# A change to a kernel

A Trainium2 kernel in raw Bass. Each change is traced through the code before it is run; then its result is given, and at the end why.

## The inputs

The reference program's inputs, by name, type and shape:

~~~text
L0_attn_x: float32 [1, 2048, 128]
L0_attn_Wq: float32 [128, 128]
L0_attn_bq: float32 [128]
L0_attn_Wk: float32 [128, 128]
L0_attn_Wv: float32 [128, 128]
L0_attn_bv: float32 [128]
L0_attn_Wo: float32 [128, 128]
L0_attn_bo: float32 [128]
L0_attn_lna_w: float32 [128]
L0_attn_lnb_w: float32 [128]
L0_attn_lnc_w: float32 [8]
L0_attn_lnd_w: float32 [8]
L0_attn_lq_w: float32 [8, 8]
L0_attn_lq_b: float32 [8]
L0_attn_lk_w: float32 [8, 8]
L0_attn_lk_b: float32 [8]
L0_attn_lv_w: float32 [8, 8]
L0_attn_lv_b: float32 [8]
L0_attn_threshold: float32 []
L0_attn_temp_base: float32 []
L0_attn_factor: float32 []
L0_ffn_router_w: float32 [8, 128]
L0_ffn_w_fc: float32 [8, 128, 512]
L0_ffn_b_fc: float32 [8, 512]
L0_ffn_w_proj: float32 [8, 512, 128]
L0_ffn_b_proj: float32 [8, 128]
L0_c: float32 [1, 128]
L0_wmod: float32 [128, 768]
L1_attn_W_in: float32 [64, 128]
L1_attn_W_out: float32 [128, 64]
L1_attn_log_decay: float32 [32]
L1_attn_frequencies: float32 [32]
L1_ffn_Wr: float32 [128, 8]
L1_ffn_br: float32 [8]
L1_ffn_ln_g: float32 [128]
L1_ffn_ln_b: float32 [128]
L1_ffn_W1: float32 [8, 128, 512]
L1_ffn_b1: float32 [8, 512]
L1_ffn_W2: float32 [8, 512, 128]
L1_ffn_b2: float32 [8, 128]
L1_c: float32 [1, 128]
L1_wmod: float32 [128, 768]
~~~

## The kernel

This version passes the check below. Parts that the changes do not touch are left out, as marked.

~~~python
from contextlib import ExitStack
import numpy as np
import concourse.bass as bass
from concourse import mybir
F32 = mybir.dt.float32
BF16 = mybir.dt.bfloat16
I32 = mybir.dt.int32
U32 = mybir.dt.uint32
ALU = mybir.AluOpType
ACT = mybir.ActivationFunctionType
AX = mybir.AxisListType
P = 128
# ... lines 13 to 15 left out
HEADS, HD = 16, 8
# ... lines 17 to 25 left out
WINDOWS = [W0, _up(W0), _up(_up(W0))]
WMIN = _down(_down(W0))
NA = -(-WINDOWS[2] // P)
NATT = NA * P
NWMAX = WINDOWS[2]
NPROBS = 8
NPOW = N.bit_length()
MASKED = -1e30
# ... lines 34 to 38 left out
RSQRT_C = 1.875 * RSQRT_S
QK_SCALE = float(HD ** -0.25)
ROUNDER = 1.5 * 2.0 ** 23
def tiles_bound(rows):
    return (rows + NE * (P - 1)) // P
GROUPS = {"far": (NA, NT, 2), "near": (0, NA, 2)}
T0 = tiles_bound(2 * N)
TFULL = (2 * (N - NATT) - NE * (P - 1) + P - 1) // P
TMIXED = 2 * (N - NATT) // P + NE
T1 = tiles_bound(N)
TMAX = 48
CHUNKS = {"far": [(a, min(a + 4, NT)) for a in range(NA, NT, 4)], "near": [(0, NA)]}
ARRIVAL = CHUNKS["far"] + CHUNKS["near"]
BANKS = [[3, 4, 5, 6], [7, 8, 9, 10], [11, 12, 13, 14], [15, 0, 1, 2]]
SLOT_OF = {j: 4 * b + i for b, tiles in enumerate(BANKS) for i, j in enumerate(tiles)}
STEPS = [(0, 3), (3, 7), (7, 11), (11, 15), (15, 16)]
BATCHES = [(0, 7), (7, 16)]
BATCH_OF = [0, 0, 1, 1, 1]
LAST = (11, 16)
SPARE = NE * NT
RING = 4
ROW0 = D + 2
ROW1 = 2 * ROW0
REST = D + 2
# ... lines 63 to 68 stand in the diff
SLOT = 8
STK = 64
OROW = 32
OW = 2 * HD + 1
Q_FIRST = {0: 1, 1: 4, 2: 6}
K_FIRST = {0: 1, 1: 2, 2: 3}
Q_COPIES = [(1, 2), (1, 3), (4, 5)]
K_COPIES = [(1, 4), (2, 5), (1, 6)]
ROW_C0, ROW_C1, ROW_BQ, ROW_BV, ROW_LNA, ROW_LNB, ROW_G, ROW_B, ROW_ROUTER = 0, 1, 2, 3, 4, 5, 6, 7, 8
NROW = ROW_ROUTER + NE
SA, CA, GA, SB, CB, GB = range(6)
TWO_PI = 2 * np.pi
TP1 = 6.28125
TP2 = float(np.float32(round((TWO_PI - TP1) * 2 ** 21) / 2 ** 21))
TP3 = float(np.float32(TWO_PI - TP1 - TP2))
def build_adaln(nc, A, out, rows0, rows1, back):
    ctx = ExitStack()
    with ctx:
        def sb(name, shape, dt=F32):
            return ctx.enter_context(nc.sbuf_tensor(name, shape, dt))
        sems = {}
        def sem(name):
            if name not in sems:
                sems[name] = ctx.enter_context(nc.semaphore(name))
            return sems[name]
# ... lines 94 to 111 left out
        before = sb("before", [P, P], BF16)
# ... lines 113 to 129 left out
        wT = sb("wT", [P, 4, D])
        ln = sb("ln", [3 * HD, HD])
        lT = sb("lT", [HD, 3 * HD])
        lmean = sb("lmean", [P, 2])
        pick = sb("pick", [HD, HEADS, HD])
        blockm = sb("blockm", [P, HEADS, HD])
        pick4 = sb("pick4", [HD, 4, OROW])
        block4 = sb("block4", [P, 4, HD])
        omap = sb("omap", [P, 4, OW])
        bias_b = sb("bias_b", [P, 2, P])
        bd = sb("bd", [P, 3, HEADS, HD])
        small = sb("small", [P, 5, HD])
        scal = sb("scal", [P, 3])
        bo_row = sb("bo_row", [P, D])
        br_row = sb("br_row", [P, NE])
        ah = sb("ah", [P, NA, D])
        ahn = sb("ahn", [P, NA, D])
        n2T = sb("n2T", [P, NATT])
        qp = sb("qp", [P, NA * HEADS, HD])
        gl_c = sb("gl_c", [P, NA * HEADS, HD])
        gl_s = sb("gl_s", [P, NA * HEADS, HD])
        gl_m = sb("gl_m", [P, NA * HEADS])
        stack = sb("stack", [P, NA * HEADS, STK], BF16)
        qs = sb("qs", [P, HEADS // 2, NATT], BF16)
# ... lines 154 to 160 stand in the diff
        asum = sb("asum", [P, 1])
        diff = sb("diff", [P, 2])
        flags = sb("flags", [P, 8])
        cw = sb("cw", [P, 3])
        tsc = sb("tsc", [P, 8])
        kidx = sb("kidx", [P, NATT])
        ridx = sb("ridx", [P, NA])
        rowm = sb("rowm", [P, NA])
        lg = sb("lg", [P, NT, NE])
        lg2 = sb("lg2", [P, NT, NE])
        cand = sb("cand", [P, NT, NE])
        first = [sb(f"first{k}", [P, NT, NE]) for k in range(2)]
        top = sb("top", [P, 3, NT])
        gate = sb("gate", [P, 2, NT])
        minus_half = sb("minus_half", [P, NT])
        region_f = sb("region_f", [1, NE])
        region = sb("region", [P, NE], BF16)
        slack = sb("slack", [P, NE])
        srcf = sb("srcf", [P, TMAX])
        src_tile = sb("src_tile", [P, TMAX], I32)
        minus_mean = sb("minus_mean", [P, NT])
        chosen = sb("chosen", [P, NT, NE], BF16)
        e_rank = sb("e_rank", [P, NE])
        tot_f = sb("tot", [P, NE * NT])
# ... lines 185 to 210 left out
        qs_f = qs[:].rearrange("p a n -> p (a n)").bitcast(F32)
# ... lines 212 to 222 left out
        gate_near = stack[:].rearrange("p g s -> p (g s)").bitcast(F32)[:, 0:2 * NA * D].rearrange("p (k j c) -> p k j c", k=2, c=D)
# ... lines 224 to 239 left out
        ps = ctx.enter_context(nc.psum_tensor("ps", [P, 8, 512], F32))
# ... lines 241 to 281 left out
        PAIRS = HEADS // 2
        def blocks(it):
            return -(-WINDOWS[it] // P)
        def units_before(it):
            return sum(PAIRS * blocks(i) for i in range(it))
        def score_bank(it, u):
            return 2 * (u % 3)
        def weight_bank(it, u):
            return 2 * ((u + PAIRS * blocks(it)) % 3)
# ... lines 291 to 307 left out
        def _(sp):
# ... lines 309 to 341 left out
            def first_tiles():
# ... lines 343 to 358 left out
                sp.wait_ge(sem("scattered_odd"), 16 * (n // 2))
                sp.wait_ge(sem("scattered_far"), 16 * (n - n // 2))
# ... lines 361 to 406 left out
        def _(pool):
# ... lines 408 to 415 left out
            pool.affine_select(out=ident[:], in_=ident[:], compare_op=ALU.not_equal, fill=1.0, base=0,
                               pattern=[[-1, P]], channel_multiplier=1).then_inc(sem("ident_set"), 1)
            pool.affine_select(out=pick[:], in_=pick[:], compare_op=ALU.not_equal, fill=1.0, base=0,
                               pattern=[[0, HEADS], [-1, HD]], channel_multiplier=1).then_inc(sem("pick_set"), 1)
            pool.affine_select(out=pick4[:], in_=pick4[:], compare_op=ALU.not_equal, fill=1.0, base=0,
                               pattern=[[0, 4], [-1, OROW]], channel_multiplier=1).then_inc(sem("pick_set"), 1)
            pool.affine_select(out=blockm[:], in_=blockm[:], compare_op=ALU.is_ge, fill=0.0, base=0,
                               pattern=[[-HD, HEADS], [0, HD]], channel_multiplier=1).then_inc(sem("p_block"), 1)
            pool.affine_select(out=block4[:], in_=block4[:], compare_op=ALU.is_ge, fill=0.0, base=0,
                               pattern=[[-OROW, 4], [0, HD]], channel_multiplier=1).then_inc(sem("p_block"), 1)
            pool.wait_ge(sem("p_block"), 2)
            pool.affine_select(out=blockm[:], in_=blockm[:], compare_op=ALU.is_ge, fill=0.0, base=HD - 1,
                               pattern=[[HD, HEADS], [0, HD]], channel_multiplier=-1).then_inc(sem("block_set"), 1)
            pool.affine_select(out=block4[:], in_=block4[:], compare_op=ALU.is_ge, fill=0.0, base=OROW - 1,
                               pattern=[[OROW, 4], [0, HD]], channel_multiplier=-1).then_inc(sem("block_set"), 1)
            pool.affine_select(out=omap[:, :, 0:HD + 1], in_=omap[:, :, 0:HD + 1], compare_op=ALU.not_equal, fill=1.0, base=0,
                               pattern=[[-OROW, 4], [-1, HD + 1]], channel_multiplier=1).then_inc(sem("block_set"), 1)
            pool.memset(stack[:].bitcast(F32), 0.0).then_inc(sem("stack_clear"), 1)
            pool.wait_ge(sem("stack_clear"), 1)
            pool.memset(stack[:, :, 1:2], -1.0).then_inc(sem("stack_clear"), 1)
            pool.memset(vpx[:], 1.0).then_inc(sem("stack_clear"), 1)
            pool.memset(blank[:], 0.0).then_inc(sem("stack_clear"), 1)
            pool.wait_ge(sem("stack_clear"), 4)
            pool.memset(blank[:].bitcast(I32)[:, :, IDX], NOWHERE).then_inc(sem("blank_set"), 1)
# ... lines 440 to 446 stand in the diff
            for k, name in enumerate(("threshold", "factor", "temp_base")):
                load(pool, scal[:, k:k + 1], A["L0_attn_" + name].partition_broadcast(P), "scalars")
            load(pool, bo_row[:], A["L0_attn_bo"].partition_broadcast(P), "scalars")
            load(pool, br_row[:], A["L1_ffn_br"].partition_broadcast(P), "scalars")
            exact = dict(allow_small_or_imprecise_dtypes=True)
            pool.iota(kidx[:], pattern=[[1, NATT]], base=0, channel_multiplier=0, **exact).then_inc(sem("kidx_set"), 1)
            pool.iota(ridx[:], pattern=[[P, NA]], base=0, channel_multiplier=1, **exact).then_inc(sem("kidx_set"), 1)
            for g in GROUPS:
                pool.memset(keep[g][:], 1.0).then_inc(sem("p_fill"), 1)
            pool.wait_ge(sem("p_fill"), 7 + len(GROUPS))
            pool.affine_select(out=before[:], in_=ones[:], compare_op=ALU.is_gt, fill=0.0, base=0,
                               pattern=[[1, P]], channel_multiplier=-1).then_inc(sem("tables_set"), 1)
            for g, (lo, hi, _) in GROUPS.items():
                pool.affine_select(out=keep[g][:], in_=keep[g][:], compare_op=ALU.is_gt, fill=0.0, base=0,
                                   pattern=[[0, NE], [1, hi - lo]], channel_multiplier=0).then_inc(sem("tables_set"), 1)
            pool.iota(e_rank[:], pattern=[[-1, NE]], base=NE, channel_multiplier=0, **exact).then_inc(sem("tables_set"), 1)
            pool.iota(step128[:], pattern=[[P, NT]], base=0, channel_multiplier=0, **exact).then_inc(sem("tables_set"), 1)
            pool.memset(bound_w[:], 1.0).then_inc(sem("tables_set"), 1)
            pool.memset(token_rows[:, :, GATE + 1:ROW1], 0.0).then_inc(sem("places_set"), 1)
            def set_places(lo, hi, base):
                pool.iota(place_of[:, lo:hi], pattern=[[P, hi - lo]], base=base + lo * P, channel_multiplier=1
                          ).then_inc(sem("places_set"), 1)
            set_places(0, NT, 0)
            pool.iota(tidx[:], pattern=[[1, TMAX]], base=0, channel_multiplier=0, **exact).then_inc(sem("tables_set"), 1)
# ... lines 471 to 475 left out
            def then(ins):
                steps[0] += 1
                ins.then_inc(sem("p_step"), 1)
                pool.wait_ge(sem("p_step"), steps[0])
            pool.wait_ge(sem("kidx_set"), 2)
# ... lines 481 to 494 left out
            def send_row(g, l, k, j, odd=False):
                pool.indirect_dma_start(ROWS[l], bass.IndirectOffsetOnAxis(ap=posu[:, k, j:j + 1], axis=0),
                                        token_rows[:, j, 0:WIDTH[l]], None).then_inc(sem("scattered_odd" if odd else "scattered_" + g), 16)
# ... lines 498 to 527 left out
            then(pool.tensor_scalar(ph[:, 2, :], ph[:, 2, :], -ROUNDER, None, ALU.add))
            for part in (TP1, TP2, TP3):
                then(pool.tensor_scalar(ph[:, 4, :], ph[:, 2, :], -part, None, ALU.mult))
                then(pool.tensor_tensor(ph[:, 3, :], ph[:, 1 if part == TP1 else 3, :], ph[:, 4, :], ALU.add))
            lim = 3.1415925
            then(pool.tensor_scalar(ph[:, 4, :], ph[:, 3, :], lim, -lim, ALU.min, ALU.max))
            then(pool.tensor_scalar(ph[:, 5, :], ph[:, 4, :], 0.0, 2.0, ALU.max, ALU.mult))
            then(pool.tensor_tensor(ph[:, 5, :], ph[:, 5, :], ph[:, 4, :], ALU.subtract))
            pool.tensor_scalar(ph[:, 5, :], ph[:, 5, :], -1.0, float(np.pi / 2), ALU.mult, ALU.add).then_inc(sem("angles"), 1)
            pool.wait_ge(sem("mod_made"), 2)
            pool.memset(oT, 0.0).then_inc(sem("oT_clear"), 1)
            pool.wait_ge(sem("oT_clear"), 1)
            then(pool.memset(rotx[0:H, 0:1], 1.0))
            then(pool.memset(rotx[H:P, 0:1], 0.0))
            then(pool.memset(roty[0:H, 0:1], 0.0))
            then(pool.memset(roty[H:P, 0:1], -1.0))
            pool.wait_ge(sem("ks_act"), 4)
            for k, p0 in enumerate((0, STK)):
                pool.memset(ks[p0:p0 + 1, :, WINDOWS[1]:NATT], MASKED).then_inc(sem("ks_masked"), 1)
                pool.wait_ge(sem("ks_masked"), k + 1)
            pool.wait_ge(sem("sines"), 1)
            c_, s_, cc, ss, t_ = ph[:, 7, :], ph[:, 6, :], turn[:, 2, :], turn[:, 3, :], turn[:, 4, :]
            then(pool.tensor_tensor(cc, c_, c_, ALU.mult))
            then(pool.tensor_tensor(ss, s_, s_, ALU.mult))
            then(pool.tensor_tensor(t_, cc, ss, ALU.add))
# ... lines 553 to 561 stand in the diff
                pool.tensor_scalar(tc, X, c, None, ALU.mult)
                then(pool.tensor_scalar(ts, Y, sn, None, ALU.mult))
                then(pool.tensor_tensor(rotx[:, L:2 * L], tc, ts, ALU.subtract))
                pool.tensor_scalar(tc, X, sn, None, ALU.mult)
                then(pool.tensor_scalar(ts, Y, c, None, ALU.mult))
                ins = pool.tensor_tensor(roty[:, L:2 * L], tc, ts, ALU.add)
                if m < NPOW - 3:
                    then(ins)
            ins.then_inc(sem("rotations"), 1)
            ready_to_send("far")
            sent = 0
            for k in range(2):
                if k:
                    pool.wait_ge(sem("scattered_far"), 16 * (sent - sent // 2))
                    pool.wait_ge(sem("scattered_odd"), 16 * (sent // 2))
# ... lines 577 to 582 stand in the diff
                    sent += 1
            for t in range(NEAR_AT):
                send_tile(0, t)
            ready_to_send("near")
            for k in range(2):
                if k:
                    pool.wait_ge(sem("scattered_near"), 16 * NA)
                    set_places(0, NA, N)
                    pool.wait_ge(sem("places_set"), 4)
                for j in range(NA):
                    send_row("near", 0, k, j)
                    send_tile(0, NEAR_AT + NA * k + j)
            for t in range(NEAR_AT + 2 * NA, T0):
                send_tile(0, t)
            pool.wait_ge(sem("scattered_near"), 16 * 2 * NA)
            set_places(0, NT, 0)
            pool.wait_ge(sem("places_set"), 5)
            def root(lo, hi):
                then(pool.tensor_scalar(rstd[:, lo:hi], mv[:, lo:hi, 1], LN_EPS, None, ALU.add))
                return pool.tensor_tensor(rstd[:, lo:hi], rstd[:, lo:hi], minus_half[:, lo:hi], ALU.pow)
            def scales(lo, hi, summed, done, value):
                pool.wait_ge(sem(summed), value)
                then(root(lo, hi))
                then(pool.tensor_tensor(minus_mean[:, lo:hi], mv[:, lo:hi, 0], rstd[:, lo:hi], ALU.mult))
# ... lines 607 to 631 left out
        def _(act):
# ... lines 633 to 635 left out
            act.copy(cols[:], ps[:, 0, 0:NROW]).then_inc(sem("cols_set"), 1)
# ... lines 637 to 641 left out
            act.copy(wT[:, 3, :], ps[:, 1, 3 * D:4 * D]).then_inc(sem("wT_set"), 1)
            m0 = modrow[0][:].rearrange("p a c -> p (a c)")
            act.wait_ge(sem("mod_made"), 1)
            act.copy(m0[:, 256:768], ps[:, 4, :]).then_inc(sem("mod_read"), 1)
            act.copy(modcol[0][:], ps[:, 5, 0:6]).then_inc(sem("mod_read"), 1)
            act.wait_ge(sem("n2"), 1)
            act.copy(m0[:, 0:256], ps[:, 3, 0:256]).then_inc(sem("mod_read"), 1)
# ... lines 649 to 652 left out
            act.copy(mr_f[:, 0:512], ps[:, 1, :]).then_inc(sem("late_read"), 1)
            act.copy(mr_f[:, 512:768], ps[:, 2, 0:256]).then_inc(sem("late_read"), 1)
            act.copy(modcol[1][:], ps[:, 3, 0:6]).then_inc(sem("late_read"), 1)
            act.wait_ge(sem("t_recur"), 1)
            for k, t in enumerate((winT, wox, woy)):
                act.copy(t[:], ps[:, 0, k * D:(k + 1) * D]).then_inc(sem("late_read"), 1)
            act.copy(b_in[:].rearrange("p l e b -> p (l e b)"), ps[:, 0, 3 * D:3 * D + 2 * NE * NB]).then_inc(sem("late_read"), 1)
            def turned(g, bank, n):
                return psb[:, bank, 0:2 * NATT].rearrange("p (a n) -> p a n", a=2)[:, :, 0:n]
            for g in range(4):
                act.wait_ge(sem("kstackT"), g + 1)
                act.copy(ks[:, 2 * g:2 * g + 2, :], turned(g, g, NATT)).then_inc(sem("ks_act"), 1)
            def stack_copy(it, step):
                g, n = step % 4, -(-WINDOWS[it] // P) * P
                act.wait_ge(sem("stackT"), 8 * it + step + 1)
                act.copy(qs[:, 2 * g:2 * g + 2, 0:n], turned(g, 6 + g % 2, n)).then_inc(sem("qs_act"), 1)
            def spread_gate(k, j):
                return act.activation(gate_matrix(k, j), ident[:], ACT.Copy, scale=gate[:, k, j:j + 1])
            def softmax_exp(it):
                nj, nw, U0 = blocks(it), WINDOWS[it], units_before(it)
                def exps(lo, hi):
                    for p in range(lo, hi):
                        if 2 * p >= NPROBS:
                            act.wait_ge(sem("weighed"), 4 * it + (2 * p - NPROBS) // 4 + 1)
                        for j in range(nj):
                            u = nj * p + j
                            b = weight_bank(it, u)
                            act.wait_ge(sem("st_ready"), U0 + u + 1)
                            act.activation(pair_probs[p % (NPROBS // 2)][:, :, j, 0:nw], ps[:, b:b + 2, 0:nw], ACT.Exp
                                           ).then_inc(sem("probs_ready"), 1)
                def take(g):
                    act.wait_ge(sem("weighed"), 4 * it + g + 1)
                    act.wait_ge(sem("oT_clear"), 1)
                    act.copy(oT[:, g, 0:nw], ps[:, 6 + g % 2, 0:nw]).then_inc(sem("o_taken"), 1)
# ... lines 687 to 699 left out
                if it == 2:
                    for k, j in [(0, j) for j in range(NA + 8, NT)] + [(1, j) for j in range(NA, NT)]:
                        ins = spread_gate(k, j)
                    ins.then_inc(sem("gates_spread"), 1)
            def router_near():
                act.wait_ge(sem("turned"), QUADS["near"] + 1)
                act.activation(n2T[:], ps[:, TURN_BANK["near"], 0:NATT], ACT.Identity, scale=modcol[0][:, CB:CB + 1],
                               bias=modcol[0][:, SB:SB + 1]).then_inc(sem("hT"), 1)
            def router_rows(g):
                lo, hi, _ = GROUPS[g]
                for q in range(-(-(hi - lo) // 4)):
                    n = min(4, hi - lo - 4 * q) * P
                    act.wait_ge(sem("turned"), QUADS[g] + q + 1)
                    if q >= 2:
                        act.wait_ge(sem("hT_used"), QUADS[g] + q - 1)
                    act.activation(hTr[:, q % 2, 0:n], ps[:, TURN_BANK[g] + q % 2, 0:n], ACT.Identity, scale=modcol[0][:, CB:CB + 1],
                                   bias=modcol[0][:, SB:SB + 1]).then_inc(sem("hT"), 1)
            def gap_exp(g):
                lo, hi, _ = GROUPS[g]
                act.wait_ge(sem("top_gap"), NTH[g])
                act.activation(top[:, 2, lo:hi], top[:, 2, lo:hi], ACT.Exp).then_inc(sem("gap_exp"), 1)
            for it in range(3):
                if it == 1:
                    router_rows("far")
# ... lines 724 to 729 stand in the diff
                    act.wait_ge(sem("angles"), 1)
                    act.activation(ph[:, 6:8, :], ph[:, 4:6, :], ACT.Sin).then_inc(sem("sines"), 1)
                    act.activation(decay[:, 0:1], fcol[:, 1:2], ACT.Exp, scale=-1.0).then_inc(sem("decay_exp"), 1)
                if it == 2:
                    gap_exp("far")
                for step in (4, 5, 6):
                    stack_copy(it, step)
                softmax_exp(it)
            def normalise(dst, tiles, source, slot, done):
                for j in tiles:
                    at = slot(j)
                    ins = act.activation(dst[:, j, :], source(j), ACT.Identity, scale=rstd[:, at:at + 1], bias=nmr[:, at:at + 1])
                ins.then_inc(sem(done), 1)
            def experts(l):
                T = NTILE[l]
                fn = (ACT.Gelu_apprx_tanh, ACT.Relu)[l]
                sc, bi = ((modcol[0][:, CB:CB + 1], modcol[0][:, SB:SB + 1]),
                          (cols[:, ROW_G:ROW_G + 1], cols[:, ROW_B:ROW_B + 1]))[l]
                def modulate(k, c):
                    t = RING * k + c
                    act.wait_ge(sem("xs_used"), t + 1 + tiles_before(l))
                    if not isinstance(t, int) or t >= 2:
                        act.wait_ge(sem("h_ready"), t - 1 + tiles_before(l))
                    act.activation(xsT[:, c % 2, :], ps[:, 4 + c % 2, 0:P], ACT.Identity, scale=sc, bias=bi
# ... lines 754 to 798 left out
            def keep(lo, hi, o):
                return act.copy(x[:, lo:hi, :], o.rearrange("p (j c) -> p j c", c=D))
            keep(NT - 1, NT, in_bank(NT - 1, NT))
            keep(0, NA, in_bank(0, NA)).then_inc(sem("x_kept"), 1)
            for tiles in BANKS[:3]:
                keep(tiles[0], tiles[0] + 4, in_bank(tiles[0], tiles[0] + 4)).then_inc(sem("x_kept"), 1)
                if tiles is BANKS[0]:
                    act.wait_ge(sem("modes_read"), 4)
                    act.copy(ps[:, 7, 0:1], decay[:, 1:2]).then_inc(sem("row_placed"), 1)
# ... lines 808 to 854 left out
            act.copy(ps[:, 6, 0:D], modrow[1][:, GB, :]).then_inc(sem("row_placed"), 1)
            experts(1)
        @block.tensor
        def _(pe):
# ... lines 859 to 908 left out
            nb = NE * NB
            pe.transpose(ps[:, 0, 3 * D:3 * D + nb], b_inr[:, 0, :], ident[0:nb, 0:nb])
            pe.transpose(ps[:, 0, 3 * D + nb:3 * D + 2 * nb], b_inr[:, 1, :], ident[0:nb, 0:nb]).then_inc(sem("t_recur"), 1)
            pe.wait_ge(sem("late_read"), 7)
            def turn_group(g, bank, nj, name):
                for a in range(2):
                    for j in range(nj):
                        at = j * HEADS + 4 * g + 2 * a
                        mm = pe.transpose(psb[:, bank, a * NATT + j * P:a * NATT + (j + 1) * P],
                                          stack[:, at:at + 2, :].rearrange("p h s -> p (h s)"), identb[:])
                mm.then_inc(sem(name), 1)
            pe.wait_ge(sem("k_stack"), 1)
            for g in range(4):
                turn_group(g, g, NA, "kstackT")
            def attend(it):
                nj, nw = -(-WINDOWS[it] // P), WINDOWS[it]
                U0, G0, C0 = units_before(it), 4 * it, 7 * it
                units = PAIRS * nj
                def turn(g):
                    turn_group(g, 6 + g % 2, nj, "stackT")
                def half(t, h):
                    return t[STK * (h % 2):STK * (h % 2) + STK, h // 2, :]
                def score(h, j, bank):
                    return pe.matmul(ps[:, bank, 0:nw], half(qs, h)[:, j * P:(j + 1) * P], half(ks, h)[:, 0:nw], start=True, stop=True)
# ... lines 933 to 945 stand in the diff
                def scores_t(lo, hi):
# ... lines 947 to 953 stand in the diff
                            pe.wait_ge(sem("qs_act"), C0 + 4 + p // 2)
                        score_t(2 * p, j, weight_bank(it, u))
                        score_t(2 * p + 1, j, weight_bank(it, u) + 1).then_inc(sem("st_ready"), 1)
                def weigh_one(g, q, jk):
                    h = 4 * g + q
                    return pe.matmul(ps[OROW * q:OROW * q + HD + 1, 6 + g % 2, 0:nw], vpx[:, jk, h, :], probs[h % NPROBS][:, jk, 0:nw],
                                     start=(jk == 0), stop=(jk == nj - 1))
                def weigh_four(g, jk):
                    if jk == 0:
                        if g < 2:
                            pe.wait_ge(sem("qs_act"), C0 + 6 + g)
                        else:
                            pe.wait_ge(sem("o_taken"), G0 + g - 1)
                        if it == 1 and g == 1:
                            pe.wait_ge(sem("counts_read"), 1)
                    pe.wait_ge(sem("probs_ready"), U0 + nj * (2 * g + 1) + jk + 1)
                    for q in range(4):
                        mm = weigh_one(g, q, jk)
                    if jk == nj - 1:
                        mm.then_inc(sem("weighed"), 1)
                def turn_out(g):
                    pe.wait_ge(sem("o_taken"), G0 + g + 1)
                    for j in range(nj):
                        mm = pe.matmul(ps[:, j, 4 * OW * g:4 * OW * (g + 1)], oT[:, g, j * P:(j + 1) * P],
                                       omap[:].rearrange("p h c -> p (h c)"), start=True, stop=True)
                    return mm
                pe.wait_ge(sem("q_stack"), it + 1)
# ... lines 981 to 985 left out
                pe.wait_ge(sem("qs_first"), it + 1)
# ... lines 987 to 989 left out
                else:
                    pe.wait_ge(sem("ks_set"), 2 * it - 1)
# ... lines 992 to 1000 left out
                if it:
                    pe.wait_ge(sem("ks_set"), 2 * it)
# ... lines 1003 to 1011 left out
                for g in range(3):
                    for jk in range(nj):
                        ahead = nj * (2 * g + 1) + 4 + 2 * jk
                        scores_t(done, min(ahead, units))
                        done = min(ahead, units)
# ... lines 1017 to 1019 left out
                scores_t(done, units)
# ... lines 1021 to 1023 left out
                pe.wait_ge(sem("probs_ready"), U0 + units - 1)
# ... lines 1025 to 1029 left out
            def router_far():
# ... lines 1031 to 1033 left out
                def turn(q):
# ... lines 1035 to 1038 left out
                    mm.then_inc(sem("turned"), 1)
# ... lines 1040 to 1048 left out
            def near_turned():
# ... lines 1050 to 1052 left out
                mm.then_inc(sem("turned"), 1)
# ... lines 1054 to 1222 left out
            def logits(b, c):
                lo, hi = BATCHES[b]
                first, last = STEPS[c]
                if first == lo:
                    pe.matmul(ps[:, 0, 0:(hi - lo) * NE], ones[0:1, :], br_row[0:1, :].unsqueeze(1).to_broadcast([1, hi - lo, NE]),
# ... lines 1228 to 1233 left out
            def picked(j, n):
                return chosen[:, j, :].unsqueeze(1).to_broadcast([P, n, NE])
            def regions(b):
                lo, hi = BATCHES[b]
                pe.matmul(ranks(b), onesb[:], region[:].unsqueeze(1).to_broadcast([P, hi - lo, NE]), start=True, stop=False)
# ... lines 1239 to 1285 left out
        def _(v):
            steps = [0]
            def then(ins):
                steps[0] += 1
                ins.then_inc(sem("v_step"), 1)
                v.wait_ge(sem("v_step"), steps[0])
# ... lines 1292 to 1325 left out
            def rowwise(ap, n):
                return ap.unsqueeze(1).to_broadcast([P, n, D])
# ... lines 1328 to 1335 left out
            then(v.tensor_reduce(lmean[0:HD, :], qk, AX.X, ALU.add))
            v.scalar_tensor_tensor(out=qk, in0=lmean[0:HD, :].unsqueeze(2).to_broadcast([HD, 2, HD]), scalar=-1.0 / HD, in1=qk,
# ... lines 1338 to 1352 left out
            for k in range(3):
                v.tensor_tensor(bd[:, k, :, :], blockm[:], ps[:, 2, k * HD:(k + 1) * HD].unsqueeze(1).to_broadcast([P, HEADS, HD]), ALU.mult)
            signal(v.scalar_tensor_tensor(out=omap[:, :, HD + 1:OW], in0=ps[:, 2, 3 * HD:4 * HD].unsqueeze(1).to_broadcast([P, 4, HD]), scalar=1.0 / QK_SCALE,
                                            in1=block4[:], op0=ALU.mult, op1=ALU.mult), "bd_set", 1)
            v.wait_ge(sem("ld_small"), 16 * 5)
            then(v.tensor_reduce(lmean[:], small[:, 0:2, :], AX.X, ALU.add))
            then(v.scalar_tensor_tensor(out=small[:, 0:2, :], in0=lmean[:].unsqueeze(2).to_broadcast([P, 2, HD]), scalar=-1.0 / HD, in1=small[:, 0:2, :],
# ... lines 1360 to 1367 left out
            def clamp_gates(l):
# ... lines 1369 to 1372 left out
                then(v.tensor_scalar(gsign[:], g, 0.0, 2.0, ALU.is_ge, ALU.mult))
# ... lines 1374 to 1376 left out
            def gate_weights(l):
                v.wait_ge(sem(f"ld_experts{l}"), 48)
                gb = ps[:, 6, 0:D].unsqueeze(1) if l else modrow[l][:, GB, :].unsqueeze(1)
                if l:
                    v.wait_ge(sem("row_placed"), 2)
                for h in range(2):
                    s = slice(NE * NB // 2 * h, NE * NB // 2 * (h + 1))
                    v.tensor_tensor(w_out[:, s, :], w_out[:, s, :], gb.to_broadcast([P, NE * NB // 2, D]), ALU.mult).then_inc(sem("out_gated"), 1)
                v.tensor_tensor(b_out[:], b_out[:], gb.to_broadcast([P, NE, D]), ALU.mult).then_inc(sem("out_gated"), 1)
            def grouped(t, nj):
                return t[:, 0:nj * HEADS, :]
            def each(ap8, nj):
                return ap8.unsqueeze(1).to_broadcast([P, nj * HEADS, HD])
            def per(ap, nj):
                return ap[:, 0:nj * HEADS].unsqueeze(2).to_broadcast([P, nj * HEADS, HD])
            def head_norm(src, nj, s1, s2, weight=None, squares=None, meanwhile=None):
                gc, gs = grouped(gl_c, nj), grouped(gl_s, nj)
                n = nj * HEADS
# ... lines 1395 to 1398 left out
                then(v.tensor_reduce(rs_v[:, 0:n], gs, AX.X, ALU.add))
# ... lines 1400 to 1406 left out
            def slot(s, nj):
                return stack[:, 0:nj * HEADS, s * SLOT:(s + 1) * SLOT]
# ... lines 1409 to 1432 left out
            def lowest(lgt, m, dst, lo, hi):
                n = hi - lo
                bc = lambda t: t.unsqueeze(2).to_broadcast([P, n, NE])
                c = cand[:, lo:hi, :]
                then(v.tensor_reduce(m, lgt, AX.X, ALU.max))
                then(v.tensor_tensor(c, lgt, bc(m), ALU.is_equal))
                then(v.tensor_tensor(c, c, e_rank[:].unsqueeze(1).to_broadcast([P, n, NE]), ALU.mult))
                then(v.tensor_reduce(posf[:, lo:hi], c, AX.X, ALU.max))
# ... lines 1441 to 1474 left out
            def per_tile(ap, n):
                return ap.unsqueeze(2).to_broadcast([P, NE, n])
            def running(dst, src, start):
                then(v.tensor_tensor_scan(dst, ones[:, 0:NE], src, start, ALU.mult, ALU.add))
            def plan_far():
                n, inc, tot, cmp_t = row_sizes("far")
                rows_of = inc[:, :, n - 1]
                then(v.scalar_tensor_tensor(out=cmp_t, in0=step128[:, 0:n].unsqueeze(1).to_broadcast([P, NE, n]), scalar=float(P),
                                            in1=per_tile(rows_of, n), op0=ALU.add, op1=ALU.is_le))
                then(v.tensor_reduce(ntile[:], cmp_t, AX.X, ALU.add))
# ... lines 1485 to 1494 left out
            def plan_near():
# ... lines 1496 to 1498 left out
                then(v.tensor_tensor(cmp_t, per_tile(base[:], n), step128[:, 0:n].unsqueeze(1).to_broadcast([P, NE, n]), ALU.is_gt))
                v.tensor_tensor(inc, inc, tot, ALU.subtract)
                then(v.tensor_reduce(ntile[:], cmp_t, AX.X, ALU.add))
# ... lines 1502 to 1506 left out
            def place(g):
# ... lines 1508 to 1511 left out
                by_row = lambda t: t[:].unsqueeze(1).to_broadcast([P, n, NE])
                c, q = cand[:, s, :], pose[:, s, :]
                then(v.tensor_tensor(q, q, inc.rearrange("p e j -> p j e"), ALU.add))
                then(v.tensor_tensor(c, q, by_row(thr), ALU.is_ge))
# ... lines 1516 to 1518 left out
                for k in range(experts):
                    then(v.tensor_tensor(cand[:, s, :], pose[:, s, :], first[k][:, s, :], ALU.mult))
                    then(v.tensor_reduce(posf[:, s], cand[:, s, :], AX.X, ALU.add))
# ... lines 1522 to 1525 left out
            def tile_experts(t0, t1, n):
                T = t1 - t0
                c = (cmp_e if n == NE else cmp_n)[:, 0:T * n].rearrange("p (t n) -> p t n", n=n)
                then(v.tensor_tensor(c, tidx[:, t0:t1].unsqueeze(2).to_broadcast([P, T, n]), bound[:, 0:n].unsqueeze(1).to_broadcast([P, T, n]), ALU.is_ge))
                if n > NE:
                    then(v.tensor_tensor(c, c, bound_w[:].unsqueeze(1).to_broadcast([P, T, n]), ALU.mult))
                then(v.tensor_reduce(eidf[:, t0:t1], c, AX.X, ALU.add))
# ... lines 1533 to 1541 left out
            def outputs(it):
                nj = -(-WINDOWS[it] // P)
                return ps[:, 0:nj, 0:HEADS * OW].rearrange("p j (h c) -> p j h c", c=OW)
            def by_head(t, nj):
                return t[:, 0:nj * HEADS].rearrange("p (j h) -> p j h", h=HEADS)
            def weights_of(it):
                nj = -(-WINDOWS[it] // P)
# ... lines 1549 to 1552 left out
                then(v.tensor_tensor(d3, d3, rowm[:, 0:nj].unsqueeze(2).to_broadcast([P, nj, HEADS]), ALU.mult))
                return d3.unsqueeze(3).to_broadcast([P, nj, HEADS, HD])
            def scaled(it, r):
                nj = -(-WINDOWS[it] // P)
                return v.tensor_tensor(att[it][:, 0:nj, :].rearrange("p j (h o) -> p j h o", o=HD), outputs(it)[:, :, :, 0:HD], r, ALU.mult)
            def next_queries(it):
                nj = -(-WINDOWS[it] // P)
                r = weights_of(it)
                gs = grouped(gl_s, nj)
                then(v.tensor_tensor(gs.rearrange("p (j h) o -> p j h o", h=HEADS), outputs(it)[:, :, :, HD + 1:OW], r, ALU.mult))
                then(v.tensor_tensor(grouped(qp, nj), grouped(qp, nj), gs, ALU.add))
                return r
            def window_of(it):
                last = it - 1
                df = diff[:, last:last + 1]
                v.wait_ge(sem("change"), it)
                then(v.tensor_scalar(df, ps[:, 3, 0:1], 1.0 / (N * D), None, ALU.mult))
                up, dn = flags[:, up_ + last:up_ + last + 1], flags[:, dn_ + last:dn_ + last + 1]
                v.tensor_scalar(up, df, 0.05, None, ALU.is_gt)
                then(v.tensor_scalar(dn, df, 0.001, None, ALU.is_lt))
                nxt = cw[:, it:it + 1]
                if it == 1:
                    then(v.tensor_scalar(nxt, up, float(_up(W0) - W0), float(W0), ALU.mult, ALU.add))
                    then(v.scalar_tensor_tensor(out=nxt, in0=dn, scalar=float(_down(W0) - W0), in1=nxt, op0=ALU.mult, op1=ALU.add))
                else:
                    then(v.scalar_tensor_tensor(out=nxt, in0=tsc[:, 6:7], scalar=up, in1=cw[:, last:last + 1], op0=ALU.mult, op1=ALU.add))
                    then(v.scalar_tensor_tensor(out=nxt, in0=tsc[:, 7:8], scalar=dn, in1=nxt, op0=ALU.mult, op1=ALU.add))
            def mask_keys(it, lo, hi):
                nw = WINDOWS[it]
                for p0 in (0, STK):
                    ins = v.tensor_scalar(ks[p0:p0 + 1, lo:hi, WMIN:nw], kidx[p0:p0 + 1, WMIN:nw].unsqueeze(1).to_broadcast([1, hi - lo, nw - WMIN]),
                                          cw[p0:p0 + 1, it:it + 1], MASKED, ALU.is_ge, ALU.mult)
                ins.then_inc(sem("ks_set"), 1)
            def first_copy(it, nj):
                v.wait_ge(sem("stackT"), 8 * it + 1)
# ... lines 1588 to 1605 stand in the diff
                if it == 0:
                    v.wait_ge(sem("kstackT"), 4)
                    v.memset(stack[:, :, 0:1], 1.0)
                if it:
                    v.wait_ge(sem("stackT"), 8 * it)
                v.memset(stack[:, :, 1:2], 0.0)
                signal(split(nj, Q_FIRST, Q_COPIES), "q_stack", it + 1)
                if it == 0:
                    first_copy(0, nj)
                    v.wait_ge(sem("projected"), 3)
                    v.wait_ge(sem("stack_clear"), 3)
                    from_bank(5, 2, vpx[:, :, :, 0:HD].rearrange("p j h o -> p (j h) o")).then_inc(sem("values"), 1)
                    v.wait_ge(sem("kidx_set"), 2)
                else:
                    then(scaled(it - 1, r))
                    af = att[it - 1][:].rearrange("p j c -> p (j c)")
                    if it == 2:
# ... lines 1623 to 1634 stand in the diff
                    v.wait_ge(sem("mod_read"), 3)
                    clamp_gates(0)
                    v.wait_ge(sem("ld_x_rest"), 16)
                    v.wait_ge(sem("ld_scalars"), 16 * 5)
                    v.tensor_tensor(wT[:, 3, :], wT[:, 3, :], modrow[0][:, GA, :], ALU.mult)
                    then(v.tensor_tensor(ahn[:, 0, :], bo_row[:], modrow[0][:, GA, :], ALU.mult))
                    then(v.tensor_tensor(x[:], x[:], rowwise(ahn[:, 0, :], NT), ALU.add))
                    layernorm(x, xn, NA, NT, "rows_far")
                    return next_queries(0)
                if it == 1:
                    choose("far")
                    def change(f, dst):
                        base, a, b = f(W0) - W0, f(_up(W0)) - _up(W0), f(_down(W0)) - _down(W0)
                        then(v.tensor_scalar(dst, flags[:, up_:up_ + 1], float(a - base), float(base), ALU.mult, ALU.add))
                        then(v.scalar_tensor_tensor(out=dst, in0=flags[:, dn_:dn_ + 1], scalar=float(b - base), in1=dst, op0=ALU.mult, op1=ALU.add))
                    change(_up, tsc[:, 6:7])
                    change(_down, tsc[:, 7:8])
                    read_counts("far")
                    plan_far()
                    place("far")
                    then(tile_experts(0, TFULL, NE))
                    v.wait_ge(sem("decay_exp"), 1)
                    then(v.tensor_scalar(decay[:, 1:2], decay[:, 0:1], 1.0, None, ALU.add))
                    then(v.reciprocal(decay[:, 1:2], decay[:, 1:2]))
# ... lines 1659 to 1671 left out
            def longest_rotations():
                v.wait_ge(sem("rotations"), 1)
                for m in (NPOW - 2, NPOW - 1):
# ... lines 1675 to 1677 left out
                    X, Y, tc, ts = rotx[:, 0:n], roty[:, 0:n], tmp_c[:, 0:n], tmp_s[:, 0:n]
                    then(v.tensor_scalar(tc, Y, sn, None, ALU.mult))
                    then(v.tensor_scalar(ts, Y, c, None, ALU.mult))
                    then(v.scalar_tensor_tensor(out=rotx[:, L:L + n], in0=X, scalar=c, in1=tc, op0=ALU.mult, op1=ALU.subtract))
                    then(v.scalar_tensor_tensor(out=roty[:, L:L + n], in0=X, scalar=sn, in1=ts, op0=ALU.mult, op1=ALU.add))
# ... lines 1683 to 1689 left out
            def experts(l):
# ... lines 1691 to 1704 left out
                def bias_up(k, c):
# ... lines 1706 to 1709 left out
                    v.tensor_tensor(hb[:, c % 2, :].rearrange("p (b t) -> p b t", b=NB), ps[:, c % RING if h_bank(l, t) is None else h_bank(l, t), :].rearrange("p (b t) -> p b t", b=NB),
                                    b_in[:, l, bass.ds(expert_of(c), 1), :].rearrange("p e b -> p (e b)").unsqueeze(2).to_broadcast([P, NB, P]), ALU.add
# ... lines 1712 to 1807 left out
            def scan(c):
# ... lines 1809 to 1815 left out
                then(v.tensor_tensor_scan(z, held.to_broadcast([P, b - a]), rx[:, a:b], carry, ALU.mult, ALU.add))
# ... lines 1817 to 1826 left out
            def choose_one(b):
                lo, hi = BATCHES[b]
                n = hi - lo
                bc = lambda t: t.unsqueeze(2).to_broadcast([P, n, NE])
# ... lines 1831 to 1833 left out
                then(v.tensor_reduce(m, pl, AX.X, ALU.max))
                signal(v.tensor_tensor(l, pl, bc(m), ALU.subtract), "lg_shifted", b + 1)
                then(v.scalar_tensor_tensor(out=c, in0=l, scalar=0.0, in1=e_rank[:].unsqueeze(1).to_broadcast([P, n, NE]), op0=ALU.is_equal, op1=ALU.mult))
                then(v.tensor_reduce(posf[:, lo:hi], c, AX.X, ALU.max))
                signal(v.tensor_tensor(chosen[:, lo:hi, :], c, bc(posf[:, lo:hi]), ALU.is_equal), "chosen", 3 + b)
            def place_one(b):
# ... lines 1840 to 1842 left out
                then(v.tensor_reduce(posf[:, lo:hi], cand[:, lo:hi, :], AX.X, ALU.add))
                signal(v.tensor_copy(posu[:, 0, lo:hi], posf[:, lo:hi]), "placed", b + 1)
            def gate_one(b):
                lo, hi = BATCHES[b]
                v.wait_ge(sem("lg_exp"), b + 1)
                then(v.tensor_reduce(posf[:, lo:hi], lg[:, lo:hi, :], AX.X, ALU.add))
                signal(v.reciprocal(token_rows[:, lo:hi, GATE], posf[:, lo:hi]), "gates_all", b + 1)
            def plan_tiles():
# ... lines 1851 to 1853 left out
                then(v.tensor_tensor(c, ps[:, bank, at:at + NE].unsqueeze(2).to_broadcast([P, NE, NT]),
                                     step128[:].unsqueeze(1).to_broadcast([P, NE, NT]), ALU.is_gt))
                then(v.tensor_reduce(ntile[:], c, AX.X, ALU.add))
# ... lines 1857 to 1860 left out
                then(v.tensor_tensor(c, c, slack[:].unsqueeze(1).to_broadcast([P, T1, NE]), ALU.mult))
                then(v.tensor_reduce(srcf[:, 0:T1], c, AX.X, ALU.add))
# ... lines 1863 to 1912 left out
~~~

## The check

Each version is built for the chip and then run in the instruction-level simulator with its race detector on. The run must end, and the outputs must be finite and agree with the reference within bounds. A version can fail by a data race, a semaphore race, a deadlock, NaN or inf, wrong values, a read of memory that it has not written, or a refusal by the build. The simulator fills memory that was never written with NaN and refuses most reads of bytes that still belong to an earlier tile. The race detector takes semaphore waits and drains, with what follows from them, as order. Queue order serves between TensorE's matmuls and transposes, except in the row-tile case below; on another engine it does not order a compute instruction's write after an earlier compute instruction's read, whatever the distance. It also counts as data races, when nothing orders them, two engines on one PSUM bank and 32-partition quadrant, reads included; two matmuls from different row tiles of one tiling mode into one bank and quadrant; and two Pool instructions in which different Q7 cores both read or both write the same 16 partitions, the cores being counted from each operand's start partition. A wait on an engine's compute instruction covers its earlier compute instructions. Most reads of SBUF or PSUM bytes last written under another tensor's name are refused, padding included.

## Change 1, to the kernel above

~~~diff
--- before.py
+++ after.py
@@ -63,6 +63,7 @@
 IDX, GATE = D, 2 * D + 1
 NOWHERE = 1 << 20
 REST_BEHIND = 5
+MASK_AT = 11
 PRO = {0: 12, 1: RING}
 NBOUND = 3 * NE
 NEAR_AT = 6
@@ -154,7 +155,6 @@
         ks = feat[:].bitcast(BF16)[:, 0:HEADS // 2 * NATT].rearrange("p (a n) -> p a n", a=HEADS // 2)
         vpx = sb("vpx", [P, NA, HEADS, HD + 1])
         oT = wmod[:].rearrange("p l c -> p (l c)").rearrange("p (g n) -> p g n", g=HEADS // 4)
-        mx = sb("mx", [P, NA, HEADS])
         den = sb("den", [P, NA * HEADS])
         att = [sb(f"att{i}", [P, NA, D]) for i in range(3)]
         att_d = sb("att_d", [P, NA * D])
@@ -440,7 +440,6 @@
             pool.memset(att[0][:], 0.0).then_inc(sem("state_set"), 1)
             pool.memset(cw[:, 0:1], float(W0)).then_inc(sem("state_set"), 1)
             pool.memset(flags[:], 0.0).then_inc(sem("state_set"), 1)
-            pool.memset(mx[:], 0.0).then_inc(sem("max_free"), 2)
             pool.wait_ge(sem("cols_set"), 1)
             pool.tensor_scalar(bias_b[:, 0, :], ones[:], cols[:, ROW_BQ:ROW_BQ + 1], None, ALU.mult).then_inc(sem("bias_set"), 1)
             pool.tensor_scalar(bias_b[:, 1, :], ones[:], cols[:, ROW_BV:ROW_BV + 1], None, ALU.mult).then_inc(sem("bias_set"), 1)
@@ -553,9 +552,19 @@
             then(pool.tensor_scalar(t_, t_, -0.5, 1.5, ALU.mult, ALU.add))
             then(pool.tensor_tensor(turn[:, 0, :], c_, t_, ALU.mult))
             then(pool.tensor_tensor(turn[:, 1, :], s_, t_, ALU.mult))
+            def mask_keys(it):
+                nw = WINDOWS[it]
+                pool.wait_ge(sem("ks_set"), 2 * it - 1)
+                for p0 in (0, STK):
+                    ins = pool.tensor_scalar(ks[p0:p0 + 1, 2:HEADS // 2, WMIN:nw], kidx[p0:p0 + 1, WMIN:nw].unsqueeze(1).to_broadcast([1, HEADS // 2 - 2, nw - WMIN]),
+                                             cw[p0:p0 + 1, it:it + 1], MASKED, ALU.is_ge, ALU.mult)
+                    if p0 == 0:
+                        then(ins)
+                ins.then_inc(sem("ks_set"), 1)
+                pool.wait_ge(sem("ks_set"), 2 * it)
             for m in range(NPOW - 2):
                 if m == NPOW - 4:
-                    pool.wait_ge(sem("q_stack"), 2)
+                    mask_keys(1)
                 L = 1 << m
                 c, sn = turn[:, 0, m:m + 1], turn[:, 1, m:m + 1]
                 X, Y, tc, ts = rotx[:, 0:L], roty[:, 0:L], tmp_c[:, 0:L], tmp_s[:, 0:L]
@@ -577,6 +586,8 @@
                     set_places(NA, NT, N)
                     pool.wait_ge(sem("places_set"), 3)
                 for j in range(NA, NT):
+                    if sent == MASK_AT:
+                        mask_keys(2)
                     if sent > 1:
                         pool.wait_ge(sem(("scattered_far", "scattered_odd")[sent % 2]), 16 * (sent // 2))
                     send_row("far", 0, k, j, odd=bool(sent % 2))
@@ -724,6 +735,9 @@
                     act.wait_ge(sem("hT_used"), 4)
                     act.copy(lg[:, NA:NT, :], ps[:, LOGIT_AT["far"][0], 0:(NT - NA) * NE].rearrange("p (j e) -> p j e", e=NE)
                              ).then_inc(sem("lg_read"), 1)
+                if it:
+                    act.wait_ge(sem("stackT"), 8 * it + 1)
+                    act.copy(qs[:, 0:2, 0:blocks(it) * P], turned(0, 6, blocks(it) * P)).then_inc(sem("qs_first"), 1)
                 for step in (1, 2, 3):
                     stack_copy(it, step)
                 if it == 0:
@@ -933,13 +947,13 @@
                 def scores(lo, hi):
                     for u in range(lo, hi):
                         p, j = divmod(u, nj)
-                        if U0 + u:
-                            pe.wait_ge(sem("max_free"), U0 + u)
+                        if U0 + u > 2:
+                            pe.wait_ge(sem("max_free"), U0 + u - 2)
                         score(2 * p, j, score_bank(it, u))
                         score(2 * p + 1, j, score_bank(it, u) + 1).then_inc(sem("s_ready"), 1)
                 def turn_maxima(g, copied):
                     pe.wait_ge(sem("qs_act"), C0 + copied)
-                    pe.wait_ge(sem("max_stack"), G0 + g + 1)
+                    pe.wait_ge(sem("max_free"), U0 + 2 * nj * (g + 1))
                     turn(g)
                 def score_t(h, j, bank):
                     return pe.matmul(ps[:, bank, 0:nw], half(ks, h)[:, j * P:(j + 1) * P], half(qs, h)[:, 0:nw], start=True, stop=True)
@@ -947,7 +961,7 @@
                     for u in range(lo, hi):
                         p, j = divmod(u, nj)
                         if u < 3:
-                            pe.wait_ge(sem("max_free"), U0 + units + u)
+                            pe.wait_ge(sem("max_free"), U0 + units + u - 2)
                         else:
                             pe.wait_ge(sem("probs_ready"), U0 + u - 2)
                         if p % 2 == 0 and j == 0:
@@ -1588,18 +1602,11 @@
                 signal(v.tensor_copy(qs[:, 0:2, 0:nj * P], psb[:, 6, 0:2 * NATT].rearrange("p (a n) -> p a n", a=2)[:, :, 0:nj * P]), "qs_first", it + 1)
             def maxima(it):
                 nj, nw, U0 = blocks(it), WINDOWS[it], units_before(it)
-                def stack_maxima(g):
-                    v.wait_ge(sem("max_free"), 2 + U0 + 2 * nj * (g + 1))
-                    v.tensor_copy(stack[:, 0:nj * HEADS, 1].rearrange("p (j h) -> p j h", h=HEADS)[:, :, 4 * g:4 * g + 4],
-                                  mx[:, 0:nj, 4 * g:4 * g + 4]).then_inc(sem("max_stack"), 1)
                 for u in range(PAIRS * nj):
                     p, j = divmod(u, nj)
-                    b = score_bank(it, u)
+                    b, at = score_bank(it, u), j * HEADS + 2 * p
                     v.wait_ge(sem("s_ready"), U0 + u + 1)
-                    v.tensor_reduce(mx[:, j, 2 * p:2 * p + 2], ps[:, b:b + 2, 0:nw], AX.X, ALU.max).then_inc(sem("max_free"), 1)
-                    if u % (2 * nj) == 0 and u:
-                        stack_maxima(u // (2 * nj) - 1)
-                stack_maxima(3)
+                    v.tensor_reduce(stack[:, at:at + 2, 1], ps[:, b:b + 2, 0:nw], AX.X, ALU.max).then_inc(sem("max_free"), 1)
             def attend(it, r=None):
                 nj = -(-WINDOWS[it] // P)
                 head_norm(qp, nj, tsc[:, it:it + 1], tsc[:, 3 + it:4 + it], squares=by_group(att_d[:]) if it == 0 else None)
@@ -1623,12 +1630,10 @@
                         then(v.tensor_tensor(att_d[:], af, att[0][:].rearrange("p j c -> p (j c)"), ALU.subtract))
                         af = att_d[:]
                     signal(v.tensor_reduce(asum[:], af, AX.X, ALU.add, apply_absolute_value=True), "asum", it)
-                    first_copy(it, nj)
                     window_of(it)
                     if it == 1:
                         v.wait_ge(sem("ks_masked"), 2)
                     mask_keys(it, 0, 2)
-                    mask_keys(it, 2, HEADS // 2)
                     then(v.tensor_scalar(rowm[:], ridx[:], cw[:, it:it + 1], None, ALU.is_lt))
                 maxima(it)
                 if it == 0:
~~~

### Trace

1. Hunks in order.
   - `MASK_AT = 11` is added.
   - SBUF tensor `mx` goes.
   - Its Pool memset goes, which raised `max_free` by 2.
   - Pool gains `mask_keys(it)`, which writes `ks` pairs 2..7 and raises `ks_set`. `mask_keys(1)` replaces a wait on `q_stack` 2 in the rotation loop.
   - `mask_keys(2)` runs in the far sends at `sent == 11`.
   - ACT takes the first `qs` copy for it ≥ 1 from bank 6 and raises `qs_first`.
   - PE's waits on `max_free` lose the offset of 2, and `turn_maxima` waits on `max_free` in place of `max_stack`.
   - DVE's maxima reduce straight into `stack[:, at:at+2, 1]`.
   - DVE's `attend` loses `first_copy` for it ≥ 1 and `mask_keys(it, 2, HEADS // 2)`.

2. The `max_free` arithmetic. Before, unit u waited for `U0 + u` with 2 preloaded, so for U0+u-2 reductions. Now `if U0 + u > 2` waits for U0+u-2.
   - With U0 = 0, u = 3 reuses banks 0 and 1 and waits for 1, so unit 0 is reduced. For u = 10 the wait is 8, so units 0..7 are done, and 7 is the previous user of that bank pair.
   - In `scores_t`, u = 0 follows the last score units and waits for U0+units-2, which covers unit units-3, three back in the rotation.
   - Units 1 and 2 at it = 0 now have no wait. Formerly that wait was met by a Pool memset, which has no PSUM access, so no bank order is lost. DVE alone raises the semaphore now.

3. Can a reduction overwrite stack bytes that PE is still transposing? `turn_group` for group g reads rows `j * HEADS + 4 * g + 2 * a` and the next one. Unit (p, j) writes rows `j * HEADS + 2 * p` and the next, which belong to group p//2.
   - A score of group p//2 needs that group's `qs`, which comes from an ACT or DVE copy that waited for `stackT` of that turn. DVE waits for `s_ready`. The chain turn, copy, score, reduce orders the write after the read.
   - Other groups' turns touch other rows.

4. Is the maximum complete when it is transposed? `turn_maxima(g)` waits for `U0 + 2 * nj * (g + 1)`. A group holds two pairs times nj units. At nj = 3, g = 0 this is 6 and g = 3 gives 24, all units. The reductions write the stack themselves, so the count covers the data.
   - The clear `v.memset(stack[:, :, 1:2], 0.0)` comes before `q_stack`, which PE awaits before any score. The next iteration's clear waits for `stackT` 8*it, so it follows the last transposed maximum.

5. Is the new reduce operand legal? Input is one PSUM operand `[P, 2, nw]`; output is bf16 `[P, 2]` in SBUF with a step of 64 elements. The Trainium skill's rule on narrow writes concerns PSUM destinations, not SBUF. Maximum selects a value and does not accumulate, and the old path rounded the same fp32 maximum to bf16 in a `tensor_copy`, so the numbers agree. Whether the builder flags a bf16 output for a max reduction cannot be read from the printed lines.

6. ACT's first copy at it = 1 and 2. It waits for `stackT` 8*it+1 and reads `turned(0, 6, ...)`, the same bank and shape as DVE's copy. PE's earlier reads of `qs` precede that turn in PE order, so the overwrite is ordered.
   - PE waits for `qs_first` it+1. Increments are DVE's 1, then ACT's 2 and 3. ACT's 2 depends on a turn after `q_stack` 2, itself after DVE's 1. No wait has two possible sources.

7. Can ACT be too late? At it = 1 it first runs `router_rows("far")`, which needs PE's `turned` and `hT_used`. The old ACT queue already put that ahead of `stack_copy(1, 1)`. The call site of `router_far` is left out; if it lay after PE's `qs_first` wait there would be a cycle, but no printed line says so. DVE supplies `rows_far` before `next_queries(0)`, so its input is ready before `attend(1)`.

8. One wait lost with DVE's `first_copy`: `stackT` 8*it+1. The following write is `mask_keys(it, 0, 2)` into `ks`, read by the previous iteration's transposed scores. `window_of` still holds `v.wait_ge(sem("change"), it)`, and PE can only form that from `asum`, which comes from outputs made after those scores. The overwrite stays ordered.

9. Pool's `mask_keys(1)`. It waits for `ks_set` 1, raised by DVE after `q_stack` 2, so the removed wait is implied. That wait also publishes `cw[:, 1:2]` and the end of the old `ks` readers. Pool writes pairs 2..7; DVE wrote 0..1; PE's group 0 reads pairs 0..1. PE's later groups wait for `ks_set` 2.
   - Increments run DVE 1, Pool 2, DVE 3, Pool 4. DVE's 3 follows scores that waited for 2, so they are ordered.
   - `kidx` was written by Pool and awaited through `kidx_set`. The earlier MASKED memset of `ks` was awaited through `ks_masked`.

10. Q7 cores: the second mask starts at partition 64, where core 0 serves partitions that a full-width instruction gives to core 4. The skill warns that consecutive Pool instructions are no barrier between cores. `if p0 == 0: then(ins)` waits before it, covering earlier work including the unawaited last rotation, and `pool.wait_ge(sem("ks_set"), 2 * it)` waits after it.

11. Deadlock through Pool? For it = 1, rotations up to m = NPOW-5 need only `sines`, from ACT's it = 0, then DVE's `ks_set` 1, which does not need Pool's mask.
   - For it = 2, far tiles are 3..15, 13 per pass, so `sent == 11` falls once, at k = 0, j = 14. The sends before it wait only for scatters. `ready_to_send("far")` is left out; its visible input is `place("far")`, issued by DVE after `maxima(1)` and before q_stack 3. Layer-0 gates go through `gate_matrix`, and `GATE` lies beyond `ROW0`, so `gap_exp("far")` appears not to be needed by these sends.
   - PE's `ks_set` 4 is then reached after eleven sends.

12. Forecast: no fault follows from the printed lines. The riskiest new access is Pool's write at partition 64 of `ks`, closed by `then(ins)` and the `ks_set` waits on both sides. Residual risk lies in the unseen `ready_to_send` and `router_far` sites, where a cycle would deadlock, and in a builder check on the bf16 maximum. A pass is expected.

Verdict before the run: it passes the check (chance of passing: 78 in 100).

### Result

The version failed with a data race.

~~~text
RaceCondition: Serialization hazard (Pool instruction with Q7 core 4 reading SBUF partitions 64-79 then Pool instruction with Q7 core 0 reading SBUF partitions 64-79): the earlier instruction completes at semaphore $113 >= 96 and engine Pool has only waited for $113 >= 80 when the current instruction issues; two Q7 cores both reading, or both writing, the same 16 SBUF partitions at the same time can corrupt data and hang the Pool engine (seen on trn2 hardware). Make the Pool engine wait for the earlier instruction's completion before it issues the current one.
Earlier instruction:
I-1099 :  PL DMACopy out=[dt.float32@rows0_set:[[130, 4992], [1, 130]]] in=[dt.float32@token_rows_set+3380:[[4160, 128], [1, 130]], dt.uint32@posu_set+13:[[32, 128], [1, 1]], R[Pool_last_index_1097]] queue=qPoolDynamic mode=Copy oob_is_err=True cce_op=AluOpType.bypass single_packet=False ant_dge_precooked=False  update:S[scattered_far]+=16
Current instruction:
I-1103 :  PL TensorScalarPtr wait:S[p_step]>=75 out=[dt.bfloat16@feat_set+263119:[[4096, 1], [384, 6], [1, 102]]] in=[dt.float32@kidx_set+24783:[[384, 1], [0, 6], [1, 102]], dt.float32@cw_set+194:[[3, 1], [1, 1]], -1000000000000000000000000000000] op0=AluOpType.is_ge reverse0=False op1=AluOpType.mult reverse1=False apply_transpose=False is_tensor_scalar_addr=False is_scalar_tensor_tensor=False is_tensor_tensor_scan=False negate_second_output=False  update:S[ks_set]++1
~~~

## Trying a fix

The earlier instruction is the far send with `posu` offset 13: k = 0, j = 13, `sent` = 10. It is even and the sixth on `scattered_far`, so it completes at 96; before issuing it, Pool waited for 16 * 5 = 80. At `sent == MASK_AT`, 11, the added `mask_keys(2)` runs before any further scatter wait. Its second `tensor_scalar` (`cw_set+194` is 64 * 3 + 2) starts at partition 64, so core 0 reads partitions 64-79 while the send reads them through core 4. `then(ins)` covers the first mask, not a DMA's completion. Send 9 is equally open: `scattered_odd` is awaited to 64, not 80. Both counts must be complete before the mask. Waits at its call suffice and leave `MASK_AT` and the send pipeline elsewhere alone; `mask_keys(1)` precedes these sends.

~~~diff
--- before.py
+++ after.py
@@ -588,4 +588,6 @@
                 for j in range(NA, NT):
                     if sent == MASK_AT:
+                        pool.wait_ge(sem("scattered_far"), 16 * (sent - sent // 2))
+                        pool.wait_ge(sem("scattered_odd"), 16 * (sent // 2))
                         mask_keys(2)
                     if sent > 1:
~~~

With `sent` = 11 the waits are 96 and 80, exactly the six even and five odd sends issued, so no far send is open when the mask starts at partition 64, and later increments are ordered after the waits. `mask_keys` waits for its own end before send 11. The sends finish without the mask, so no cycle is added. What remains is a fault later in the run that this one hid, or a Pool DMA in left-out lines. Chance of passing: 87 in 100.

The patched version passed the check.

The run confirms that both waits before `mask_keys(2)` close the hazard and that no further fault shows in the simulator; the patched version was not run on a chip. The patch cures the fault and keeps the mask on Pool. "Both counts must be complete before the mask" is too strong: only the second mask instruction, at partition 64, needs them. Sends 9 and 10 thus no longer overlap the first one. Waits between the two would serve, and so, likely, would `MASK_AT = 13`, after the waits at k = 1; neither was run.

## Why change 1 failed

The deciding rule comes from the check's statement: two Pool instructions in which different Q7 cores read the same 16 partitions need the later one to wait for the earlier one's completion. A scatter reports completion on its own semaphore, and a wait on a neighbouring Pool compute instruction does not show it.

Before the change DVE wrote these masks, and the printed Pool work between the far sends, `set_places(NA, NT, N)`, came after waits for all sends made so far.

The failing kernel was not run on a chip, but the message calls the hazard seen on trn2 hardware and able to corrupt data and hang Pool, so a chip run could be harmed.

The trace in hindsight. Step 10 went wrong. It rightly put partition 64 on core 0 for the mask and core 4 for a full-width instruction, then closed on `if p0 == 0: then(ins)` as "covering earlier work". That wait covers Pool's compute instructions, while `send_row` ends in `.then_inc(sem("scattered_odd" if odd else "scattered_" + g), 16)`. The Trainium skill says a DMA's data has landed only when its full increment arrives.

Step 11 placed the mask correctly at j = 14 after eleven sends and said the sends before it "wait only for scatters", but never set 16 * (sent // 2) against the number of sends issued. That comparison was open before the run. Step 12 named the right instruction as the riskiest, but for its write to `ks`, where the message reports its reads, and relied on the same insufficient line.

To carry over. When a Pool instruction is put among scatters issued from Pool and its start partition makes a different Q7 core read, or write, the same 16 partitions as theirs, as partition 64 does here, count the scatters issued against the values waited for on their own semaphores. A wait on a neighbouring Pool compute instruction does not show that they have completed.
